# A change to a kernel

A Trainium2 kernel in Tile for eight cores. Each change is traced through the code before it is run; then its result is given, and at the end why.

## The inputs

From the reference program:

~~~python
kernel_name = 'mk_decoder_postln_d1_seqx_r8_7327cc'
~~~

The reference program's inputs, by name, type and shape, before any split over the cores:

~~~text
x: bfloat16 [4, 256, 128]
ctx_1024: bfloat16 [4, 1601, 128]
fside_BxSxS2_0: bfloat16 [4, 256, 1601]
mask_Bx1x1xS2_ff0: bfloat16 [4, 1, 1, 1601]
L0_attn_Wqkv: bfloat16 [384, 128]
L0_attn_Wo: bfloat16 [128, 128]
L0_xattn_Wq: bfloat16 [4, 128, 16, 64]
L0_xattn_Wk: bfloat16 [4, 128, 16, 64]
L0_xattn_Wv: bfloat16 [4, 128, 16, 64]
L0_xattn_Wo: bfloat16 [4, 16, 64, 128]
L0_xattn_Wth: bfloat16 [4, 1, 32]
L0_xattn_bth: bfloat16 [4, 32]
L0_xattn_Wto: bfloat16 [4, 32, 1]
L0_xattn_bto: bfloat16 [4, 1]
L0_xattn_Wf1: bfloat16 [4, 128, 512]
L0_xattn_bf1: bfloat16 [4, 512]
L0_xattn_Wf2: bfloat16 [4, 512, 128]
L0_xattn_bf2: bfloat16 [4, 128]
L0_ffn_Wg: bfloat16 [8, 128]
L0_ffn_W1: bfloat16 [8, 256, 128]
L0_ffn_W2: bfloat16 [8, 128, 256]
L0_ffn_W3: bfloat16 [8, 256, 128]
~~~

## The kernel

This version passes the check below. Parts that the changes do not touch are left out, as marked.

~~~python
import math
import numpy as np
import ml_dtypes
import concourse.bass as bass
import concourse.tile as tile
from concourse import mybir
from concourse.kernels.custom_comms.mesh import tile_mesh_allgather_device, tile_mesh_alltoall_device
BF = mybir.dt.bfloat16
F16 = mybir.dt.float16
F32 = mybir.dt.float32
U16 = mybir.dt.uint16
AF = mybir.ActivationFunctionType
ALU = mybir.AluOpType
AX = mybir.AxisListType
EN = mybir.EngineType
GROUPS = [list(range(8))]
L = 4
NT = 13
T2 = 1601
TL = [128] * 12 + [65]
BA = ("core_a", "core_b")
ALL = ("core_a", "core_b", "hbm")
NACT0 = 11
NPOOL0 = 2
NACT = 3
# ... lines 26 to 40 left out
def _tables():
# ... lines 42 to 46 left out
    for h in range(2):
        a = ang[h * 128:(h + 1) * 128].T
        rope[h, :, 0, :] = np.tile(np.cos(a), (16, 1))
        rope[h, :, 1, :] = np.tile(np.sin(a) * np.where(np.arange(8) % 2 == 0, -1.0, 1.0)[:, None], (16, 1))
# ... lines 51 to 60 left out
def kernel(tc, ins, outs):
    nc = tc.nc
    V, S, P, T = nc.vector, nc.scalar, nc.gpsimd, nc.tensor
# ... lines 64 to 69 left out
    with tc.sbuf_pool(name="c", bufs=1) as C, tc.sbuf_pool(name="w2", bufs=2) as W2, \
            tc.sbuf_pool(name="wk", bufs=4) as WK, tc.psum_pool(name="ps", bufs=1) as PS:
        def ct(shape, dt, name, tag=None):
            return C.tile(shape, dt, name=name, tag=tag or name)
        def ps_s(shape=(128, 1024), dt=F32):
            return PS.tile(list(shape), dt, name="ps_s", tag="s", bufs=2)
        def ps_m(shape=(128, 512), dt=F32):
            return PS.tile(list(shape), dt, name="ps_m", tag="m", bufs=1)
        x_d = ins["x"]
        xo_b = ct([128, 128], BF, "xo_b")
        xk_b = ct([128, 2, 128], BF, "xk_b")
# ... lines 81 to 90 left out
        wown = [WK.tile([128, L, 128], BF, name=f"wown{i}", tag="p", bufs=7) for i in range(4)]
        eown = WK.tile([128, 6, 128], BF, name="eown", tag="p", bufs=7)
        nc.sync.dma_start(out=dist[:], in_=ins["fside_BxSxS2_0"][0])
        wq_d = ins["L0_attn_Wqkv"]
        for i, nm in enumerate(("L0_xattn_Wth", "L0_xattn_bth", "L0_xattn_Wto")):
            a = ins[nm]
            a = a[:, :].flatten() if len(a.shape) == 2 else a[:, :, :].flatten()
            nc.scalar.dma_start(out=par[:, i, :], in_=a.partition_broadcast(128))
        nc.sync.dma_start(out=wqkv[:, 0:3], in_=wq_d[:, :].rearrange("(t p) d -> p t d", p=128))
# ... lines 100 to 102 left out
        for i, nm in enumerate(("Wq", "Wk", "Wv")):
            nc.scalar.dma_start(out=wown[i][:], in_=ins["L0_xattn_" + nm][:, :, :, :].rearrange("l d n h -> d l (n h)"))
        nc.sync.dma_start(out=xo_b[:], in_=x_d[0, bass.ds(hsel * 128, 128), :])
        nc.sync.dma_start(out=rope_q[:], in_=rope_d[bass.ds(hsel, 1)].rearrange("o p c f -> p (o c) f"))
        nc.sync.dma_start(out=rope_k[:], in_=rope_d[:, :, :, :].rearrange("h p c f -> p h c f"))
        nc.sync.dma_start(out=hmask[:], in_=hm_d[:, :])
        nc.sync.dma_start(out=wown[3][:], in_=ins["L0_xattn_Wo"][:, :, :, :].rearrange("l n h d -> (n h) l d"))
        nc.sync.dma_start(out=cmask[:], in_=cm_d[bass.ds(hsel, 1)].rearrange("o p c f -> p (o c) f"))
        nc.sync.dma_start(out=wo_n[:], in_=ins["L0_attn_Wo"][:, :])
        nc.sync.dma_start(out=ctxn[:, 0:12, :], in_=ins["ctx_1024"][0, 0:1536, :].rearrange("(t p) d -> p t d", p=128))
        nc.sync.dma_start(out=ctxn[0:65, 12, :], in_=ins["ctx_1024"][0, 1536:T2, :])
        mk = ins["mask_Bx1x1xS2_ff0"][0, 0, 0, :]
        nc.sync.dma_start(out=eown[:, 0:2, :], in_=ins["L0_ffn_W1"][0].rearrange("(k p) c -> p k c", p=128))
        nc.sync.dma_start(out=eown[:, 2:4, :], in_=ins["L0_ffn_W3"][0].rearrange("(k p) c -> p k c", p=128))
        nc.sync.dma_start(out=eown[:, 4:6, :], in_=ins["L0_ffn_W2"][0].rearrange("c (k h) -> c k h", k=2))
        wf1_t, wf2_t, bf1_t, bf2_t = [[None] * L for _ in range(4)]
        def load_layer(l):
            wf1_t[l] = W2.tile([128, 512], BF, name=f"wf1{l}", tag="wf1")
            nc.sync.dma_start(out=wf1_t[l][:], in_=ins["L0_xattn_Wf1"][l])
            wf2_t[l] = W2.tile([128, 4, 128], BF, name=f"wf2{l}", tag="wf2")
            nc.sync.dma_start(out=wf2_t[l][:], in_=ins["L0_xattn_Wf2"][l].rearrange("(c p) d -> p c d", p=128))
            bf1_t[l] = W2.tile([1, 512], BF, name=f"bf1{l}", tag="bf1")
            bf2_t[l] = W2.tile([1, 128], BF, name=f"bf2{l}", tag="bf2")
            nc.sync.dma_start(out=bf1_t[l][:], in_=ins["L0_xattn_bf1"][l].unsqueeze(0))
            nc.sync.dma_start(out=bf2_t[l][:], in_=ins["L0_xattn_bf2"][l].unsqueeze(0))
        idb = ct([128, 128], BF, "idb")
        idf = ct([128, 128], F32, "idf")
        for t_ in (idb, idf):
            P.memset(t_[:], 0.0)
            P.affine_select(out=t_[:], in_=t_[:], compare_op=ALU.not_equal, fill=1.0, base=0,
                            pattern=[[-1, 128]], channel_multiplier=1)
        P.memset(maskr[:], -1e30)
        nc.sync.dma_start(out=maskr[0:12, :], in_=mk[0:1536].rearrange("(t p) -> t p", p=128))
        nc.sync.dma_start(out=maskr[12:13, 0:65], in_=mk[1536:T2].unsqueeze(0))
        load_layer(0)
        onesf = ct([128, 128], F32, "onesf")
        V.memset(onesf[:], 1.0)
        onesb = ct([128, 128], BF, "onesb")
        V.memset(onesb[:], 1.0)
        half = ct([128, 2], F32, "half")
        V.memset(half[:, 0:1], 0.5)
# ... lines 144 to 148 left out
        RD = ct([128, 102], F32, "RD")
        V.memset(RD[:], 1.0)
        V.memset(RD[:, 16:80], 1e-19)
        lift = ct([128, 1], F32, "lift")
        V.memset(lift[:], 45.0)
        D = ct([128, NT, 128], F16, "D")
# ... lines 155 to 169 left out
        G = ct([128, 32], F32, "G")
        def params(a):
            V.tensor_scalar(absw[:, a], w_[:, a], -1.0, None, ALU.mult)
            V.tensor_tensor(absw[:, a], absw[:, a], w_[:, a], ALU.max)
            V.tensor_scalar(absw[:, a], absw[:, a], 1e-30, None, ALU.max)
            V.reciprocal(stB[:, a], absw[:, a])
            V.tensor_scalar(sB[:, a], w_[:, a], 0.0, 2.0, ALU.is_ge, ALU.mult)
            V.scalar_tensor_tensor(stB[:, a], stB[:, a], -1.0, b_[:, a], ALU.mult, ALU.mult)
            V.tensor_scalar(sB[:, a], sB[:, a], -1.0, None, ALU.add)
            V.tensor_scalar(stB[:, a], stB[:, a], 60000.0, -60000.0, ALU.min, ALU.max)
            V.tensor_tensor(gB[:, a], absw[:, a], o_[:, a], ALU.mult)
            V.tensor_scalar(nstB[:, a], stB[:, a], -1.0, None, ALU.mult)
# ... lines 182 to 184 left out
        def hinge_weights(l):
            hw = W2.tile([128, 8, 128], F16, name=f"hw{l}", tag="hw")
            P.tensor_tensor(
                hw[:].rearrange("p a (q c) -> p a q c", c=32),
                m32[:].unsqueeze(1).unsqueeze(1).to_broadcast([128, 8, 4, 32]),
                G[:, 8 * l:8 * l + 8].unsqueeze(2).unsqueeze(3).to_broadcast([128, 8, 4, 32]), ALU.mult)
            return hw
        def stats(src):
            st = WK.tile([128, 6], F32, name="st", tag="st")
            V.bn_stats(st[:], src)
            mv = WK.tile([128, 2], F32, name="mv", tag="mv")
            V.bn_aggr(mv[:], st[:])
            return mv
        def layernorm(dst, src, filler=None):
            mv = stats(src)
            ve_ = WK.tile([128, 1], F32, name="ve_", tag="ve_")
            V.tensor_scalar(ve_[:], mv[:, 1:2], 1e-5, None, ALU.add)
            rs = WK.tile([128, 1], F32, name="rs", tag="rs")
            P.tensor_tensor(rs[:], ve_[:], half[:, 1:2], ALU.pow)
            if filler:
                filler()
            V.tensor_scalar(dst, src, mv[:, 0:1], rs[:], ALU.subtract, ALU.mult)
        def norm(dst, src, filler=None):
            mv = stats(src)
            sd = WK.tile([128, 1], F32, name="sd", tag="sd")
            P.tensor_tensor(sd[:], mv[:, 1:2], half[:, 0:1], ALU.pow)
            if filler:
                filler()
            rs = WK.tile([128, 1], F32, name="rs", tag="rs")
            V.tensor_scalar(rs[:], sd[:], 1e-6, None, ALU.add)
            V.reciprocal(rs[:], rs[:])
            V.tensor_scalar(dst, src, mv[:, 0:1], rs[:], ALU.subtract, ALU.mult)
        H = ct([128, 32, NT * 128], F16, "H")
        Df = D[:].rearrange("p a b -> p (a b)")
        done = set()
        def hinge(l, k, eng):
            c = 32 * l + k
            done.add(c)
            if eng is S:
                S.activation(H[:, k, :], Df, AF.Relu, bias=nstB[:, c:c + 1], scale=sB[:, c:c + 1])
            else:
                n = 4 if eng is P else 1
                w = NT * 128 // n
                for i in range(n):
                    eng.tensor_scalar(H[:, k, w * i:w * i + w], Df[:, w * i:w * i + w], sB[:, c:c + 1], stB[:, c:c + 1],
                                      ALU.mult, ALU.max)
        def banks(l):
            b = ["a0", "a1", "a2", "m"]
            return b if l % 2 == 0 else b[2:] + b[:2]
        class Bias:
            LO = (0, 512, 1024, 1536)
            def __init__(self, l, order, hw):
                self.l, self.order, self.i = l, order, 0
                self.bank, self.left, self.ready = {}, [8] * 4, []
                self.hw, self.tag = hw, banks(l)
                self.E = W2.tile([128, NT, 128], BF, name=f"E{l}", tag="E", bufs=1)
            def fill(self, n):
                while n > 0 and self.i < len(self.order):
                    c, a = self.order[self.i]
                    if not all(32 * self.l + 4 * a + r in done for r in range(4)):
                        return
                    self.i += 1
                    n -= 1
                    lo = self.LO[c]
                    w = 512 if c < 3 else 128
                    first = c not in self.bank
                    if first:
                        self.bank[c] = PS.tile([128, 512], F32, name=f"bias{c}", tag=self.tag[c])
                    self.left[c] -= 1
                    T.matmul_sparse(self.bank[c][:, 0:w], self.hw[:, a, :], tags[:], H[:, 4 * a:4 * a + 4, lo:lo + w],
                                    start=first, stop=(self.left[c] == 0))
                    if self.left[c] == 0:
                        self.ready.append(c)
            def exps(self, n=4):
                for c in self.ready[:n]:
                    lo = self.LO[c]
                    w = 512 if c < 3 else 128
                    S.activation(self.E[:].rearrange("p a b -> p (a b)")[:, lo:lo + w], self.bank[c][:, 0:w], AF.Exp,
                                 bias=negm[:, self.l:self.l + 1])
                self.ready = self.ready[n:]
        class NoBias:
            def fill(self, n):
                pass
            def exps(self, n=4):
                pass
        x = ct([128, 128], F32, "x")
        def xhatT(src, name, B, n, filler=None, filler2=None):
            xh = WK.tile([128, 128], BF, name=name, tag="xh")
            norm(xh[:], src, filler)
            B.fill(n)
            B.exps(3)
            m = ps_s((128, 128), BF)
            T.transpose(m[:], xh[:], idb[:])
            r = WK.tile([128, 128], BF, name=name + "T", tag="xhT")
            if filler2:
                filler2()
            V.tensor_copy(r[:], m[:])
            return r
        def queries(l, xT_, filler=None):
            qt = ct([128, 16, 128], BF, "qt", "g1")
            pqt = [ps_s((128, 4, 128)) for _ in range(2)]
            for n in range(8):
                T.matmul(pqt[n // 4][:, n % 4, :], AM[l][:, n // 2, n % 2, :], xT_[:], start=True, stop=True)
            if filler:
                filler()
            V.tensor_copy(qt[:, 0:4, :], pqt[0][:])
            S.copy(qt[:, 4:8, :], pqt[1][:])
            def fin(j):
                pq2 = PS.tile([128, 4, 128], F32, name="pq2", tag=banks(l)[3])
                for i in range(4):
                    n = 8 + 4 * j + i
                    T.matmul(pq2[:, i, :], AM[l][:, n // 2, n % 2, :], xT_[:], start=True, stop=True)
                if j == 0:
                    V.tensor_copy(qt[:, 8 + 4 * j:12 + 4 * j, :], pq2[:])
                else:
                    S.copy(qt[:, 8 + 4 * j:12 + 4 * j, :], pq2[:])
            return qt, fin
        def evac(acc, ob, act, l, hf):
            rd = RD[:, 16 + 16 * l + 8 * hf:24 + 16 * l + 8 * hf]
            for i in range(3):
                n = 3 if i < 2 else 2
                V.reciprocal(rd[:, 3 * i:3 * i + n], acc[i][:, 0:n, 128])
            for i in range(3):
                n = 3 if i < 2 else 2
                if i == 1 and act:
                    for j in range(3):
                        S.mul(ob[:, 3 + j, :], acc[i][:, j, 0:128], rd[:, 3 + j:4 + j])
                else:
                    V.tensor_tensor(ob[:, 3 * i:3 * i + n, :], acc[i][:, 0:n, 0:128],
                                    rd[:, 3 * i:3 * i + n].unsqueeze(2).to_broadcast([128, n, 128]), ALU.mult)
        def project(l, hf, oT, py, hd=range(8)):
            for h in range(8):
                n = 8 * hf + hd[h]
                T.matmul(py, oT[:, h, :], AM[l][:, n // 2, 2 + n % 2, :], start=(h == 0), stop=(h == 7))
        def attention(l, qt, fin, B):
            E = B.E
            ps, acc = {}, {}
            X = banks(l)
            def front(u):
                hf, t = divmod(u, NT)
                tl = TL[t]
                s = ps_s()
                for j in range(2):
                    T.matmul(s[0:tl, 512 * j:512 * j + 512], ctxT[:, 128 * t:128 * t + tl],
                             qt[:, 8 * hf + 4 * j:8 * hf + 4 * j + 4, :], start=True, stop=True)
                p = WK.tile([128, 8, 128], BF, name="p", tag="p", bufs=7)
                S.activation(p[0:tl].rearrange("p a b -> p (a b)"), s[0:tl, :], AF.Exp, bias=lift[0:tl, :])
                ps[u] = p
            def mult(u):
                hf, t = divmod(u, NT)
                tl = TL[t]
                eng = P if (u % 2 == 1 and 3 <= u < 24) else V
                eng.tensor_tensor(ps[u][0:tl], ps[u][0:tl], E[0:tl, t, :].unsqueeze(1).to_broadcast([tl, 8, 128]), ALU.mult)
            def back(u):
                hf, t = divmod(u, NT)
                tl = TL[t]
                if t == 0:
                    acc[hf] = [PS.tile([128, 3, 129], F32, name=f"acc{i}", tag=X[(i + 3 * hf) % 4]) for i in range(3)]
                for h in range(8):
                    T.matmul(acc[hf][h // 3][:, h % 3, :], ps[u][0:tl, h, :], ctxe[0:tl, t, :],
                             start=(t == 0 and h % 3 == 0), stop=(t == NT - 1), skip_group_check=True)
                del ps[u]
            more = l + 1 < L
            hw = None
            todo = list(range(26)) if more else []
            def hv_(n):
                for _ in range(n):
                    if todo:
                        hinge(l + 1, todo.pop(0), V)
            hv_(2)
            for u in range(2 * NT):
                front(u)
# ... lines 357 to 366 left out
                if u == 16:
                    ob = WK.tile([128, 8, 128], BF, name="ob", tag="ob", bufs=1)
                    evac(acc[0], ob, False, l, 0)
                    mult(u)
                if u in (3, 6):
                    fin(u // 3 - 1)
                if u == 19:
                    m = PS.tile([128, 8, 128], BF, name="ep", tag=X[2])
                    for h in range(8):
                        T.transpose(m[:, h, :], ob[:, h, :], idb[:])
                    oT = WK.tile([128, 8, 128], BF, name="oT", tag="oT", bufs=1)
                    V.tensor_copy(oT[:, 0:4, :], m[:, 0:4, :])
                    S.copy(oT[:, 4:8, :], m[:, 4:8, :])
                if u == 21:
                    py = PS.tile([128, 128], F32, name="ey", tag=X[2])
                    project(l, 0, oT, py[:])
                    V.tensor_tensor(x[:], x[:], py[:], ALU.add)
                if more and u == 24:
                    hw = hinge_weights(l + 1)
                hv_(0 if u in (0, 1, 2, 15, 16, 17) else (2 if u in (5, 7, 9, 11) else 1))
            hv_(32)
            if more:
                hinge(l + 1, 30, S)
            for u in range(21, 26):
                back(u)
            return acc[1], hw
        todo = {S: list(range(NACT0)), P: [], V: list(range(NACT0 + NPOOL0, 32))}
        for k in range(NACT0, NACT0 + NPOOL0):
            todo[P] += [(k, i) for i in range(8)]
        def hv_(n):
            for _ in range(min(n, len(todo[V]))):
                hinge(0, todo[V].pop(0), V)
        def ha_(n):
            for _ in range(min(n, len(todo[S]))):
                hinge(0, todo[S].pop(0), S)
        def hp_(n):
            for _ in range(min(n, len(todo[P]))):
                k, i = todo[P].pop(0)
                done.add(k)
                w = NT * 128 // 8
                P.tensor_scalar(H[:, k, w * i:w * i + w], Df[:, w * i:w * i + w], sB[:, k:k + 1], stB[:, k:k + 1],
                                ALU.mult, ALU.max)
        MS = tc.manual_schedule(engines={EN.PE, EN.DVE, EN.Activation, EN.Pool})
        MS.__enter__()
        rmx = ct([128, 800], BF, "rmx", "g5")
        rmn = ct([128, 800], BF, "rmn")
        for (r_, op) in ((rmx, ALU.max), (rmn, ALU.min)):
            V.tensor_tensor(r_[:], dist[:, 0:800], dist[:, 800:1600], op)
        params(slice(0, 32))
        pd = [PS.tile([128, 8, 128], BF, name=f"pd{i}", tag=f"a{i}") for i in range(2)]
        for t in list(range(7, 13)) + list(range(7)):
            T.transpose(pd[t // 7][0:TL[t], t % 7, :], dist[:, 128 * t:128 * t + TL[t]], idb[:])
        S.copy(D[:, 7:12, :], pd[1][:, 0:5, :])
        S.copy(D[0:65, 12, :], pd[1][0:65, 5, :])
        V.tensor_copy(D[:, 0:7, :], pd[0][:, 0:7, :])
        hw0 = hinge_weights(0)
        wqT = ct([128, 5, 128], BF, "wqT")
        xT = ct([128, 3, 128], BF, "xT")
        pt = ps_s((128, 16, 128), BF)
        for i in range(5):
            T.transpose(pt[:, i, :], wqkv[:, i, :], idb[:])
        T.transpose(pt[:, 6, :], xk_b[:, 0, :], idb[:])
        T.transpose(pt[:, 7, :], xk_b[:, 1, :], idb[:])
        S.copy(wqT[:], pt[:, 0:5, :])
        S.copy(xT[:, 1:3, :], pt[:, 6:8, :])
        pt2 = PS.tile([128, 128], BF, name="pt2", tag="a2")
        T.transpose(pt2[:], xo_b[:], idb[:])
        S.copy(xT[:, 0, :], pt2[:])
        ha_(1)
        pq = PS.tile([128, 2, 128], F32, name="pq", tag="a0")
        pk = PS.tile([128, 2, 256], F32, name="pk", tag="a1")
# ... lines 438 to 442 left out
        pv = PS.tile([128, 2, 128], F32, name="pv", tag="a2")
        T.matmul(pv[:, 0, :], xT[:, 1, :], wqT[:, 2, :], start=True, stop=True)
        T.matmul(pv[:, 1, :], xT[:, 2, :], wqT[:, 2, :], start=True, stop=True)
        hv_(1)
        hp_(4)
        for (r_, op) in ((rmx, ALU.max), (rmn, ALU.min)):
            V.tensor_tensor(r_[:, 0:400], r_[:, 0:400], r_[:, 400:800], op)
            V.tensor_tensor(r_[:, 0:200], r_[:, 0:200], r_[:, 200:400], op)
            V.tensor_tensor(r_[:, 0:1], r_[:, 0:1], dist[:, 1600:1601], op)
        rg = ct([128, 2], F32, "rg")
        V.tensor_reduce(rg[:, 0:1], rmx[:, 0:200], AX.X, ALU.max)
        V.tensor_reduce(rg[:, 1:2], rmn[:, 0:200], AX.X, ALU.min, negate=True)
        ka = ct([128, 2, 2, 128], F32, "ka", "g5")
# ... lines 456 to 468 left out
        wTs = [WK.tile([128, 6, 128], BF, name=f"wT{i}", tag="p", bufs=7) for i in range(2)]
        S.copy(wTs[0][:], pw[:, 0:6, :])
        def fold(l, dst, ps):
            wT, l3 = wTs[l // 2], 3 * (l % 2)
            for j in range(2):
                a = slice(64 * j, 64 * j + 64)
                T.matmul(ps[:, 4 * j, :], wT[a, l3, :], wT[a, l3 + 1, :], start=True, stop=True)
                T.matmul(ps[:, 4 * j + 1, :], wT[a, l3 + 2, :], wown[3][a, l, :], start=True, stop=True)
        AM = {0: W2.tile([128, 8, 4, 128], BF, name="AM0", tag="AM")}
# ... lines 478 to 480 left out
        S.mul(mine0[:, 0:2, :], pf[:, 0:5:4, :], 0.125)
        S.copy(mine0[:, 2:4, :], pf[:, 1:6:4, :])
        tile_mesh_allgather_device(tc, AM[0][:].rearrange("p r j d -> p r (j d)"), mine0[:].rearrange("p j d -> p (j d)"),
                                   "R p c -> S p R c", replica_groups=GROUPS)
        S.copy(wTs[1][:], pw[:, 6:12, :])
        qm = ct([128, 16, 128], BF, "qm", "g1")
        for h in range(8):
            V.tensor_scalar(qm[:, h, :], qT[:], hmask[:, h:h + 1], None, ALU.mult)
        hp_(2)
        po = PS.tile([128, 16, 9], F32, name="po", tag="m")
        un, sp = [(0, 0), (1, 0), (0, 1), (1, 1)], {}
        def sfront(i):
            kt, hf = un[i]
            s = ps_s()
            for j in range(2):
                T.matmul(s[:, 512 * j:512 * j + 512], kT[:, kt, :],
                         qm[:, 8 * hf + 4 * j:8 * hf + 4 * j + 4, :], start=True, stop=True)
            p = WK.tile([128, 8, 128], BF, name="p", tag="p", bufs=7)
            S.activation(p[:].rearrange("p a b -> p (a b)"), s[:], AF.Exp, scale=1.0 / math.sqrt(8.0))
            sp[i] = p
        def sback(i):
            kt, hf = un[i]
            p = sp.pop(i)
            V.tensor_tensor(p[:], p[:], cmask[:, kt, :].unsqueeze(1).to_broadcast([128, 8, 128]), ALU.mult)
            for h in range(8):
                hh = 8 * hf + h
                T.matmul(po[:, hh, :], p[:, h, :], ve[:, kt, hh, :],
                         start=(i == 0 and h == 0), stop=(kt == 1), skip_group_check=True)
        sfront(0)
        sfront(1)
# ... lines 511 to 521 left out
        sfront(2)
        ha_(1)
        pr = PS.tile([2, 128], F32, name="pr", tag="a2")
        T.transpose(pr[:], rg[:], idf[:])
        sback(0)
        r1 = ct([2, 1], F32, "r1")
        V.tensor_reduce(r1[:], pr[:], AX.X, ALU.max)
        gs = ct([128, 128], F32, "gs")
        V.tensor_tensor(gs[:], gB[:], stB[:], ALU.mult)
        r2 = ct([2, 2], F32, "r2")
        V.tensor_scalar(r2[:], idf[0:2, 0:2], r1[:], None, ALU.mult)
        corr = ct([128, 4], F32, "corr")
        V.tensor_reduce(corr[:, 0:1], gs[:, 0:NACT0], AX.X, ALU.add)
        V.tensor_reduce(corr[:, 1:4], gs[:].rearrange("p (l k) -> p l k", k=32)[:, 1:4, 32 - NACT:32], AX.X, ALU.add)
        sfront(3)
        sback(1)
        pr2 = PS.tile([128, 2], F32, name="pr2", tag="a2")
        T.matmul(pr2[:], onesf[0:2, :], r2[:], start=True, stop=True)
        kn = ct([128, 32], F32, "kn")
        V.tensor_tensor(kn[:], s4[:], st4[:], ALU.mult)
        hv_(1)
        V.tensor_tensor(kn[:], kn[:], m32[:], ALU.mult)
        sback(2)
        cand = ct([128, 3], F32, "cand")
        V.tensor_reduce(cand[:, 0:1], kn[:], AX.X, ALU.add)
        V.tensor_copy(cand[:, 1:2], pr2[:, 0:1])
        V.tensor_scalar(cand[:, 2:3], pr2[:, 1:2], -1.0, None, ALU.mult)
        fc = ct([128, 3, 32], F32, "fc")
        V.tensor_scalar(cand[:, 0:1], cand[:, 0:1], cand[:, 1:2], cand[:, 2:3], ALU.min, ALU.max)
        for i in (1, 2, 0):
            V.scalar_tensor_tensor(fc[:, i, :], s4[:], cand[:, i:i + 1], st4[:], ALU.mult, ALU.max)
        sback(3)
        ha_(2)
        pt3 = PS.tile([128, 128], BF, name="pt3", tag="a2")
        T.transpose(pt3[:], wo_n[:], idb[:])
        woT = ct([128, 128], BF, "woT")
        V.tensor_copy(woT[:], pt3[:])
        hp_(5)
        mrow = ct([16, 1], F32, "mrow")
        V.tensor_reduce(mrow[:], maskr[:], AX.X, ALU.max)
        pm1 = ps_s((1, 16))
        T.transpose(pm1[:], mrow[:], idf[0:16, 0:16])
        mm1 = ct([1, 1], F32, "mm1")
        V.tensor_tensor(fc[:], fc[:], g4[:].unsqueeze(1).to_broadcast([128, 3, 32]), ALU.mult)
        f3 = ct([128, 3], F32, "f3")
        f1 = ct([128, 2], F32, "f1")
        V.tensor_reduce(mm1[:], pm1[:], AX.X, ALU.max, negate=True)
        pm2 = ps_s((128, 1))
        T.matmul(pm2[:], onesf[0:1, :], mm1[:], start=True, stop=True)
        nmx = ct([128, 1], F32, "nmx")
        V.tensor_reduce(f3[:], fc[:], AX.X, ALU.add)
        V.tensor_copy(nmx[:], pm2[:])
        pm3 = PS.tile([128, 16], BF, name="pm3", tag="a0")
        T.transpose(pm3[:], maskr[:], idb[0:16, 0:16])
        wmask = ct([128, 16], F32, "wmask")
        S.activation(wmask[:], pm3[:], AF.Exp, bias=nmx[:])
        rsa = RD[:, 0:16]
        V.reciprocal(rsa[:], po[:, :, 8])
        V.tensor_reduce(f1[:, 0:1], f3[:], AX.X, ALU.max)
        V.tensor_reduce(f1[:, 1:2], f3[:], AX.X, ALU.min, negate=True)
        oa = ct([128, 128], BF, "oa")
        V.tensor_tensor(oa[:].rearrange("p (h c) -> p h c", c=8), po[:, :, 0:8],
                        rsa[:].unsqueeze(2).to_broadcast([128, 16, 8]), ALU.mult)
        ptm = ps_s((128, 128), BF)
        T.transpose(ptm[:], oa[:], idb[:])
        oaT = ct([128, 128], BF, "oaT")
        pr3 = PS.tile([2, 128], F32, name="pr3", tag="a2")
        T.transpose(pr3[:], f1[:], idf[:])
        hv_(1)
        V.tensor_copy(oaT[:], ptm[:])
        py = ps_s((128, 128))
        T.matmul(py[:], oaT[:], woT[:], start=True, stop=True)
        x1 = ct([128, 128], F32, "x1")
        xr = ct([128, 128], F32, "xr")
        ha_(2)
        m1 = ct([2, 4], F32, "m1")
        V.tensor_reduce(m1[:], pr3[:].rearrange("p (l k) -> p l k", l=4), AX.X, ALU.max, negate=True)
        V.tensor_tensor(xr[:], py[:], xo_b[:], ALU.add)
        pr4 = PS.tile([128, 1, 4], F32, name="pr4", tag="a2")
        T.matmul(pr4[:, 0, :], onesf[0:1, :], m1[0:1, :], start=True, stop=True)
        negm = ct([128, 4], F32, "negm")
        layernorm(x1[:], xr[:], lambda: V.tensor_tensor(negm[:], pr4[:, 0, :], corr[:], ALU.add))
        ctxT = ct([128, NT * 128], BF, "ctxT")
        pc = ps_s((128, 16, 128), BF)
        for t in range(NT):
            T.transpose(pc[:, t, 0:TL[t]], ctxn[0:TL[t], t, :], idb[0:TL[t], 0:TL[t]])
        S.copy(ctxT[:, 0:1024], pc[:, 0:8, :].rearrange("p a b -> p (a b)"))
        S.copy(ctxT[:, 1024:T2], pc[:].rearrange("p a b -> p (a b)")[:, 1024:T2])
        ha_(2)
        qt, fin = queries(0, xhatT(x1[:], "xa", NoBias(), 0, lambda: hv_(1), lambda: hv_(1)), lambda: hv_(2))
        ctxe = ct([128, NT, 129], BF, "ctxe")
        V.tensor_copy(ctxe[:, :, 128], wmask[:, 0:NT])
        for t in range(NT):
            (V if t < 6 else P).tensor_scalar(ctxe[0:TL[t], t, 0:128], ctxn[0:TL[t], t, :], wmask[0:TL[t], t:t + 1], None, ALU.mult)
        V.tensor_copy(x[:], x1[:])
        P.tensor_scalar(RD[:, 100:101], cand[:, 1:2], 30000.0, None, ALU.is_le)
        P.tensor_scalar(RD[:, 101:102], cand[:, 2:3], -30000.0, None, ALU.is_ge)
        gapm = ct([128, 2, 16], F32, "gapm", "kn")
        V.tensor_scalar(gapm[:, 0, :], pm3[:], nmx[:], -80.0, ALU.add, ALU.is_ge)
        V.tensor_scalar(gapm[:, 1, :], pm3[:], nmx[:], -230.0, ALU.add, ALU.is_le)
        P.tensor_tensor(RD[:, 84:100], gapm[:, 0, :], gapm[:, 1, :], ALU.add)
        hp_(32)
        mine1 = ct([128, 18, 128], BF, "mine1", "mine1")
        for (l, o) in ((1, 0), (2, 0), (3, 0)):
            pf = ps_s((128, 8, 128))
            fold(l, None, pf)
            S.mul(mine1[:, 4 * l - 4:4 * l - 2, :], pf[:, 0:5:4, :], 0.125)
            S.copy(mine1[:, 4 * l - 2:4 * l, :], pf[:, 1:6:4, :])
        pe = ps_s((128, 16, 128), BF)
        for i in range(6):
            T.transpose(pe[:, i, :], eown[:, i, :], idb[:])
        S.copy(mine1[:, 12:18, :], pe[:, 0:6, :])
        min_d = nc.dram_tensor("own_weights", [128, 18 * 128], BF)
        all_d = nc.dram_tensor("all_weights", [8, 128, 18 * 128], BF)
        nc.sync.dma_start(out=min_d[:, :], in_=mine1[:].rearrange("p a b -> p (a b)"))
        tile_mesh_allgather_device(tc, all_d[:, :, :], min_d[:, :], replica_groups=GROUPS, stream="w")
        ha_(32)
        B = Bias(0, [(c, a) for a in (4, 0, 5, 1, 6, 3, 2, 7) for c in (0, 1, 2, 3)], hw0)
        for _ in range(20):
            B.fill(32)
            hv_(1)
        am0_d = nc.dram_tensor("layer0_weights", [128, 4096], BF)
        nc.sync.dma_start(out=am0_d[:, :], in_=AM[0][:].rearrange("p r j d -> p (r j d)"))
        def load_am(l):
            AM[l] = W2.tile([128, 8, 4, 128], BF, name=f"AM{l}", tag="AM")
            nc.sync.dma_start(out=AM[l][:].rearrange("p r j d -> p r (j d)"),
                              in_=all_d[:, :, 512 * l - 512:512 * l].rearrange("r p c -> p r c"))
        B.fill(32)
        B.exps(1)
        load_am(1)
        order = [(c, a) for c in (0, 1) for a in range(6)] + [(0, 6), (1, 6)] + [(2, a) for a in range(7)] + \
            [(c, 7) for c in (0, 1, 2)] + [(3, a) for a in range(8)]
        if True:
            for l in range(L):
                if l + 1 < L:
                    load_layer(l + 1)
                if l in (1, 2):
                    load_am(l + 1)
                more = l + 1 < L
                acc, hw = attention(l, qt, fin, B)
                B = Bias(l + 1, order, hw) if more else NoBias()
                ob = WK.tile([128, 8, 128], BF, name="ob", tag="ob", bufs=1)
                B.fill(5)
                evac(acc, ob, True, l, 1)
                mt = [ps_s((128, 4, 128), BF) for _ in range(2)]
                oT = WK.tile([128, 8, 128], BF, name="oT", tag="oT", bufs=1)
                hd = (0, 1, 2, 6, 7, 3, 4, 5)
                for h in range(8):
                    T.transpose(mt[h // 4][:, h % 4, :], ob[:, hd[h], :], idb[:])
                V.tensor_copy(oT[:, 0:4, :], mt[0][:])
                S.copy(oT[:, 4:8, :], mt[1][:])
                if more:
                    hinge(l + 1, 31, S)
                    hinge(l + 1, 29, S)
                    hinge(l + 1, 26, V)
                    hinge(l + 1, 27, V)
                B.fill(4)
                py = ps_s((128, 128))
                project(l, 1, oT, py[:], hd)
                V.tensor_tensor(x[:], x[:], py[:], ALU.add)
                if not more:
                    ok = ct([128, 102], F32, "ok", "gs")
                    okn = ct([128, 1], F32, "okn")
                    bad_i = ct([1, 1], mybir.dt.int32, "bad_i")
                def check():
                    V.tensor_scalar(ok[:], RD[:], 1e-30, None, ALU.is_ge)
                    V.tensor_scalar(RD[:, 16:80], RD[:, 16:80], 1e18, None, ALU.mult)
                    V.scalar_tensor_tensor(ok[:], RD[:], 1e10, ok[:], ALU.is_le, ALU.mult, accum_out=okn[:])
                def count():
                    pn = PS.tile([1, 1], F32, name="pn", tag="m")
                    T.matmul(pn[:], okn[:], onesf[:, 0:1], start=True, stop=True)
                    return pn
                def ffn_bias(ph, c0):
                    for c in range(2):
                        T.matmul(ph[:, c, :], bf1_t[l][:, 128 * (c0 + c):128 * (c0 + c) + 128], onesb[0:1, :], start=(c == 0),
                                 stop=False, skip_group_check=True)
                def ffn1(ph, c0):
                    for c in range(2):
                        T.matmul(ph[:, c, :], wf1_t[l][:, 128 * (c0 + c):128 * (c0 + c) + 128], xT_[:], start=False, stop=True,
                                 skip_group_check=True)
                ph = [ps_s((128, 2, 128))]
                ffn_bias(ph[0], 0)
                xT_ = xhatT(x[:], "xf", B, 8, (lambda: hinge(l + 1, 28, V)) if more else check)
                B.fill(1)
                if not more:
                    pn = count()
                ffn1(ph[0], 0)
                ph.append(ps_s((128, 2, 128)))
                ffn_bias(ph[1], 2)
                ffn1(ph[1], 2)
                hs = WK.tile([128, 4, 128], BF, name="hs", tag="hs", bufs=1)
                V.tensor_scalar(hs[:, 0:2, :], ph[0][:], 0.0, None, ALU.max)
                if not more:
                    V.tensor_scalar(bad_i[:], pn[:], 128.0 * 102 - 0.5, None, ALU.is_lt)
                S.activation(hs[:, 2:4, :], ph[1][:], AF.Relu)
                py = ps_s((128, 128))
                B.fill(2)
                T.matmul(py[:], onesb[0:1, :], bf2_t[l][:], start=True, stop=False)
                for c in range(4):
                    T.matmul(py[:], hs[:, c, :], wf2_t[l][:, c, :], start=False, stop=(c == 3))
                if not more:
                    bad = nc.values_load(bad_i[0:1, 0:1], min_val=0, max_val=1)
                V.tensor_tensor(x[:], x[:], py[:], ALU.add)
                if l + 1 < L:
                    xT_ = xhatT(x[:], "xa", B, 12)
                    qt, fin = queries(l + 1, xT_)
                    B.fill(32)
        Hf = H[:].rearrange("p a b -> p (a b)").bitcast(BF)
        def hv(i, inner):
            return Hf[:, 2048 * i:2048 * i + 2048].rearrange("p (a b) -> p a b", b=inner)
        wg = ct([128, 1], BF, "wg")
        nc.sync.dma_start(out=wg[:], in_=ins["L0_ffn_Wg"][0, :].unsqueeze(1))
        w1T, w3T, w2T = hv(3, 128), hv(4, 128), hv(5, 128)
        for i, w_ in enumerate((w1T, w3T, w2T)):
            nc.sync.dma_start(out=w_.rearrange("p (r k) c -> p r (k c)", k=2),
                              in_=all_d[:, :, 1536 + 256 * i:1792 + 256 * i].rearrange("r p c -> p r c"))
        def slow():
            o = [13312]
            def al(n, dt=BF):
                w = n * (2 if dt is F32 else 1)
                o[0] += w
                v = Hf[:, o[0] - w:o[0]]
                return v.bitcast(F32) if dt is F32 else v
            cmn, LB, TMP, LG = al(256, F32), al(1602, F32)[:, 0:T2], al(1602, F32)[:, 0:T2], al(1602, F32)[:, 0:T2]
            nm, den, rr = al(1, F32), al(1, F32), al(1, F32)
# ... lines 747 to 750 left out
            aml = al(4096).rearrange("p (r j d) -> p r j d", j=4, d=128)
            wf1, wf2, hs = al(512), al(512).rearrange("p (c d) -> p c d", d=128), al(512).rearrange("p (c d) -> p c d", d=128)
            bf1, bf2 = al(512)[0:1], al(128)[0:1]
            for kt in range(2):
                m = ps_s((128, 128), BF)
                T.transpose(m[:], cmask[:, kt, :], idb[:])
                V.tensor_scalar(cmn[:, 128 * kt:128 * kt + 128], m[:], -1.0, 1e30, ALU.add, ALU.mult)
            for h in range(16):
                V.tensor_scalar(qh, qT[:], hmask[:, h:h + 1], None, ALU.mult)
                sc_ = ps_s((128, 256))
                T.matmul(sc_[:], qh, kT[:].rearrange("p a b -> p (a b)"), start=True, stop=True)
                V.scalar_tensor_tensor(LG[:, 0:256], sc_[:], 1.0 / math.sqrt(8.0), cmn, ALU.mult, ALU.add)
                V.tensor_reduce(nm, LG[:, 0:256], AX.X, ALU.max, negate=True)
                S.activation(pb[:, 0:256], LG[:, 0:256], AF.Exp, bias=nm, accum_out=den)
                m = ps_s((128, 2, 128), BF)
                for kt in range(2):
                    T.transpose(m[:, kt, :], pb[:, 128 * kt:128 * kt + 128], idb[:])
                V.tensor_copy(PT[:, 0:2, :], m[:])
                po_ = ps_s((128, 8))
# ... lines 770 to 773 left out
            m = ps_s((128, 128), BF)
            T.transpose(m[:], oaf, idb[:])
            V.tensor_copy(oaT2, m[:])
            py = ps_s((128, 128))
            T.matmul(py[:], oaT2, woT[:], start=True, stop=True)
            V.tensor_tensor(xr[:], py[:], xo_b[:], ALU.add)
            layernorm(x1[:], xr[:])
            V.tensor_copy(x[:], x1[:])
# ... lines 782 to 848 left out
        def hf(a, n, dt=BF):
            v = Hf[:, a:a + n]
            return v if dt is BF else v.bitcast(dt)
        hps, us, vs = {}, {}, {}
        def ffn_mm(g):
            h1 = PS.tile([128, 4, 128], F32, name="h1", tag=("a0", "a2")[g % 2])
            h3 = PS.tile([128, 4, 128], F32, name="h3", tag=("a1", "m")[g % 2])
            for (h, w) in ((h1, w1T), (h3, w3T)):
                for c in range(4):
                    T.matmul(h[:, c, :], w[:, 4 * g + c, :], x2T[:, 0:128], start=True, stop=True)
            hps[g] = (h1, h3)
        def ffn_th(g):
            us[g] = hf(16384 + 4096 * g, 1024, F32).rearrange("p (a b) -> p a b", b=128)
            S.activation(us[g], hps[g][0][:], AF.Tanh, scale=0.5)
        def ffn_u(g):
            V.scalar_tensor_tensor(us[g], us[g], 1.0, hps[g][0][:], ALU.add, ALU.mult)
        def ffn_v(g):
            vs[g] = hf(18432 + 4096 * g, 512).rearrange("p (a b) -> p a b", b=128)
            V.tensor_tensor(vs[g], us[g], hps[g][1][:], ALU.mult)
        def before_gather():
            norm(xn[:], x[:])
            V.tensor_tensor(xn[:], xn[:], x1[:], ALU.add)
            layernorm(x2[:], xn[:])
            V.tensor_copy(hl[:, 0, :], x2[:])
            V.tensor_tensor(hl[:, 1, :], x2[:], hl[:, 0, :], ALU.subtract)
# ... lines 874 to 916 left out
        NA = 3
        SEQ = (0, 7, 1, 2, 6, 4, 3, 5)
# ... lines 919 to 951 left out
        for k in range(2):
            ye = PS.tile([128, 4, 128], F32, name="ye", tag=("a0", "a2")[k])
# ... lines 954 to 974 left out
~~~

## The check

Each version is built for the chip and then run in the instruction-level simulator with its race detector on. The run must end, and the outputs must be finite and agree with the reference within bounds. A version can fail by a data race, a semaphore race, a deadlock, NaN or inf, wrong values, a read of memory that it has not written, or a refusal by the build. The simulator fills memory that was never written with NaN and refuses most reads of bytes that still belong to an earlier tile. Tile gives a tile its slot at its first write; tiles of one tag take their slots in the order in which the code first writes them, while other ready work may be reordered; a deadlock over slots is found when the kernel is built. The race detector takes semaphore waits and drains, with what follows from them, as order. Queue order serves between TensorE's matmuls and transposes, except in the row-tile case below; on another engine it does not order a compute instruction's write after an earlier compute instruction's read, whatever the distance. It also counts as data races, when nothing orders them, two engines on one PSUM bank and 32-partition quadrant, reads included; two matmuls from different row tiles of one tiling mode into one bank and quadrant; and two Pool instructions in which different Q7 cores both read or both write the same 16 partitions, the cores being counted from each operand's start partition. A wait on an engine's compute instruction covers its earlier compute instructions. Most reads of SBUF or PSUM bytes last written under another tensor's name are refused, padding included.

## Change 1, to the kernel above

~~~diff
--- before.py
+++ after.py
@@ -115,15 +115,15 @@
         nc.sync.dma_start(out=eown[:, 0:2, :], in_=ins["L0_ffn_W1"][0].rearrange("(k p) c -> p k c", p=128))
         nc.sync.dma_start(out=eown[:, 2:4, :], in_=ins["L0_ffn_W3"][0].rearrange("(k p) c -> p k c", p=128))
         nc.sync.dma_start(out=eown[:, 4:6, :], in_=ins["L0_ffn_W2"][0].rearrange("c (k h) -> c k h", k=2))
-        wf1_t, wf2_t, bf1_t, bf2_t = [[None] * L for _ in range(4)]
+        wf1_t, wf2_t, bf2_t = [[None] * L for _ in range(3)]
+        bf1r = ct([16, 128], BF, "bf1r")
+        nc.sync.dma_start(out=bf1r[:], in_=ins["L0_xattn_bf1"][:, :].rearrange("l (c p) -> (l c) p", p=128))
         def load_layer(l):
             wf1_t[l] = W2.tile([128, 512], BF, name=f"wf1{l}", tag="wf1")
             nc.sync.dma_start(out=wf1_t[l][:], in_=ins["L0_xattn_Wf1"][l])
             wf2_t[l] = W2.tile([128, 4, 128], BF, name=f"wf2{l}", tag="wf2")
             nc.sync.dma_start(out=wf2_t[l][:], in_=ins["L0_xattn_Wf2"][l].rearrange("(c p) d -> p c d", p=128))
-            bf1_t[l] = W2.tile([1, 512], BF, name=f"bf1{l}", tag="bf1")
             bf2_t[l] = W2.tile([1, 128], BF, name=f"bf2{l}", tag="bf2")
-            nc.sync.dma_start(out=bf1_t[l][:], in_=ins["L0_xattn_bf1"][l].unsqueeze(0))
             nc.sync.dma_start(out=bf2_t[l][:], in_=ins["L0_xattn_bf2"][l].unsqueeze(0))
         idb = ct([128, 128], BF, "idb")
         idf = ct([128, 128], F32, "idf")
@@ -294,7 +294,7 @@
                 for i in range(4):
                     n = 8 + 4 * j + i
                     T.matmul(pq2[:, i, :], AM[l][:, n // 2, n % 2, :], xT_[:], start=True, stop=True)
-                if j == 0:
+                if j == 0 or l + 1 == L:
                     V.tensor_copy(qt[:, 8 + 4 * j:12 + 4 * j, :], pq2[:])
                 else:
                     S.copy(qt[:, 8 + 4 * j:12 + 4 * j, :], pq2[:])
@@ -333,7 +333,7 @@
             def mult(u):
                 hf, t = divmod(u, NT)
                 tl = TL[t]
-                eng = P if (u % 2 == 1 and 3 <= u < 24) else V
+                eng = P if (more and u % 2 == 1 and 3 <= u < 24) else V
                 eng.tensor_tensor(ps[u][0:tl], ps[u][0:tl], E[0:tl, t, :].unsqueeze(1).to_broadcast([tl, 8, 128]), ALU.mult)
             def back(u):
                 hf, t = divmod(u, NT)
@@ -376,7 +376,7 @@
                         T.transpose(m[:, h, :], ob[:, h, :], idb[:])
                     oT = WK.tile([128, 8, 128], BF, name="oT", tag="oT", bufs=1)
                     V.tensor_copy(oT[:, 0:4, :], m[:, 0:4, :])
-                    S.copy(oT[:, 4:8, :], m[:, 4:8, :])
+                    (S.copy if more else V.tensor_copy)(oT[:, 4:8, :], m[:, 4:8, :])
                 if u == 21:
                     py = PS.tile([128, 128], F32, name="ey", tag=X[2])
                     project(l, 0, oT, py[:])
@@ -390,7 +390,7 @@
             for u in range(21, 26):
                 back(u)
             return acc[1], hw
-        todo = {S: list(range(NACT0)), P: [], V: list(range(NACT0 + NPOOL0, 32))}
+        todo = {S: list(range(NACT0)), P: [], V: list(range(16, 32)) + list(range(NACT0 + NPOOL0, 16))}
         for k in range(NACT0, NACT0 + NPOOL0):
             todo[P] += [(k, i) for i in range(8)]
         def hv_(n):
@@ -537,6 +537,7 @@
         sback(1)
         pr2 = PS.tile([128, 2], F32, name="pr2", tag="a2")
         T.matmul(pr2[:], onesf[0:2, :], r2[:], start=True, stop=True)
+        hv_(1)
         kn = ct([128, 32], F32, "kn")
         V.tensor_tensor(kn[:], s4[:], st4[:], ALU.mult)
         hv_(1)
@@ -556,6 +557,7 @@
         T.transpose(pt3[:], wo_n[:], idb[:])
         woT = ct([128, 128], BF, "woT")
         V.tensor_copy(woT[:], pt3[:])
+        hv_(1)
         hp_(5)
         mrow = ct([16, 1], F32, "mrow")
         V.tensor_reduce(mrow[:], maskr[:], AX.X, ALU.max)
@@ -570,6 +572,7 @@
         T.matmul(pm2[:], onesf[0:1, :], mm1[:], start=True, stop=True)
         nmx = ct([128, 1], F32, "nmx")
         V.tensor_reduce(f3[:], fc[:], AX.X, ALU.add)
+        hv_(1)
         V.tensor_copy(nmx[:], pm2[:])
         pm3 = PS.tile([128, 16], BF, name="pm3", tag="a0")
         T.transpose(pm3[:], maskr[:], idb[0:16, 0:16])
@@ -594,12 +597,16 @@
         x1 = ct([128, 128], F32, "x1")
         xr = ct([128, 128], F32, "xr")
         ha_(2)
+        hp_(2)
         m1 = ct([2, 4], F32, "m1")
         V.tensor_reduce(m1[:], pr3[:].rearrange("p (l k) -> p l k", l=4), AX.X, ALU.max, negate=True)
         V.tensor_tensor(xr[:], py[:], xo_b[:], ALU.add)
         pr4 = PS.tile([128, 1, 4], F32, name="pr4", tag="a2")
         T.matmul(pr4[:, 0, :], onesf[0:1, :], m1[0:1, :], start=True, stop=True)
         negm = ct([128, 4], F32, "negm")
+        B = Bias(0, [(c, a) for a in (4, 0) for c in (0, 1)] + [(c, a) for a in (5, 1) for c in (0, 1)] +
+                 [(c, a) for a in (4, 0, 5, 1) for c in (2, 3)] + [(c, a) for a in (6, 7, 2, 3) for c in (0, 1, 2, 3)], hw0)
+        B.fill(4)
         layernorm(x1[:], xr[:], lambda: V.tensor_tensor(negm[:], pr4[:, 0, :], corr[:], ALU.add))
         ctxT = ct([128, NT * 128], BF, "ctxT")
         pc = ps_s((128, 16, 128), BF)
@@ -609,6 +616,9 @@
         S.copy(ctxT[:, 1024:T2], pc[:].rearrange("p a b -> p (a b)")[:, 1024:T2])
         ha_(2)
         qt, fin = queries(0, xhatT(x1[:], "xa", NoBias(), 0, lambda: hv_(1), lambda: hv_(1)), lambda: hv_(2))
+        hv_(2)
+        B.fill(12)
+        ha_(1)
         ctxe = ct([128, NT, 129], BF, "ctxe")
         V.tensor_copy(ctxe[:, :, 128], wmask[:, 0:NT])
         for t in range(NT):
@@ -630,13 +640,15 @@
         pe = ps_s((128, 16, 128), BF)
         for i in range(6):
             T.transpose(pe[:, i, :], eown[:, i, :], idb[:])
+        T.transpose(pe[:, 6, 0:16], bf1r[:], idb[0:16, 0:16])
         S.copy(mine1[:, 12:18, :], pe[:, 0:6, :])
+        bf1c = ct([128, 16], F32, "bf1c")
+        S.copy(bf1c[:], pe[:, 6, 0:16])
         min_d = nc.dram_tensor("own_weights", [128, 18 * 128], BF)
         all_d = nc.dram_tensor("all_weights", [8, 128, 18 * 128], BF)
         nc.sync.dma_start(out=min_d[:, :], in_=mine1[:].rearrange("p a b -> p (a b)"))
         tile_mesh_allgather_device(tc, all_d[:, :, :], min_d[:, :], replica_groups=GROUPS, stream="w")
         ha_(32)
-        B = Bias(0, [(c, a) for a in (4, 0, 5, 1, 6, 3, 2, 7) for c in (0, 1, 2, 3)], hw0)
         for _ in range(20):
             B.fill(32)
             hv_(1)
@@ -691,32 +703,26 @@
                     pn = PS.tile([1, 1], F32, name="pn", tag="m")
                     T.matmul(pn[:], okn[:], onesf[:, 0:1], start=True, stop=True)
                     return pn
-                def ffn_bias(ph, c0):
-                    for c in range(2):
-                        T.matmul(ph[:, c, :], bf1_t[l][:, 128 * (c0 + c):128 * (c0 + c) + 128], onesb[0:1, :], start=(c == 0),
-                                 stop=False, skip_group_check=True)
                 def ffn1(ph, c0):
                     for c in range(2):
-                        T.matmul(ph[:, c, :], wf1_t[l][:, 128 * (c0 + c):128 * (c0 + c) + 128], xT_[:], start=False, stop=True,
-                                 skip_group_check=True)
-                ph = [ps_s((128, 2, 128))]
-                ffn_bias(ph[0], 0)
+                        T.matmul(ph[:, c, :], wf1_t[l][:, 128 * (c0 + c):128 * (c0 + c) + 128], xT_[:], start=True, stop=True)
                 xT_ = xhatT(x[:], "xf", B, 8, (lambda: hinge(l + 1, 28, V)) if more else check)
-                B.fill(1)
+                ph = [ps_s((128, 2, 128)) for _ in range(2)]
+                ffn1(ph[0], 0)
+                ffn1(ph[1], 2)
                 if not more:
                     pn = count()
-                ffn1(ph[0], 0)
-                ph.append(ps_s((128, 2, 128)))
-                ffn_bias(ph[1], 2)
-                ffn1(ph[1], 2)
                 hs = WK.tile([128, 4, 128], BF, name="hs", tag="hs", bufs=1)
-                V.tensor_scalar(hs[:, 0:2, :], ph[0][:], 0.0, None, ALU.max)
+                for c in range(2):
+                    V.tensor_scalar(hs[:, c, :], ph[0][:, c, :], bf1c[:, 4 * l + c:4 * l + c + 1], 0.0, ALU.add, ALU.max)
                 if not more:
                     V.tensor_scalar(bad_i[:], pn[:], 128.0 * 102 - 0.5, None, ALU.is_lt)
-                S.activation(hs[:, 2:4, :], ph[1][:], AF.Relu)
+                for c in range(2, 4):
+                    S.activation(hs[:, c, :], ph[1][:, c - 2, :], AF.Relu, bias=bf1c[:, 4 * l + c:4 * l + c + 1])
+                B.fill(1)
                 py = ps_s((128, 128))
+                T.matmul(py[:], onesb[0:1, :], bf2_t[l][:], start=True, stop=False)
                 B.fill(2)
-                T.matmul(py[:], onesb[0:1, :], bf2_t[l][:], start=True, stop=False)
                 for c in range(4):
                     T.matmul(py[:], hs[:, c, :], wf2_t[l][:, c, :], start=False, stop=(c == 3))
                 if not more:
~~~

### Trace

1. The diff, hunk by hunk.
 - Constants: `bf1_t` and tag `bf1` go. `bf1r` [16,128] BF is loaded once on the SP queue.
 - `fin`: on the last layer, j=1 is evacuated by V instead of S (tag `banks(l)[3]`).
 - `mult`: the last layer never uses P.
 - oT's upper half is copied by V on the last layer.
 - `todo[V]` becomes 16..31, then 13..15.
 - `hv_(1)` is added after pr2, after woT and after f3. `hp_(2)` is added after `ha_(2)`.
 - `B = Bias(0, ...)` with a new order moves ahead of the x1 layernorm, with `B.fill(4)` there. It touches tags a0 and a1.
 - After `queries(0, ...)` come `hv_(2)`, `B.fill(12)` and `ha_(1)`. These touch a0, a1, a2 and m.
 - `pe[:, 6, 0:16]` gets bf1r transposed, and `bf1c` [128,16] F32 is copied from it. The old `B =` goes.
 - FFN: the bias matmuls go. The bias is applied at evacuation, and fills are reordered.

2. bf1 layout. `"l (c p) -> (l c) p"` with p=128 gives row 4l+c. The transpose of [16,128] with `idb[0:16, 0:16]` gives [128,16], both BF. `pe` takes 4 KiB, two banks. Index 6 covers bytes 1536 to 1567 of the first bank, beside indices 0 to 5. The new transpose clears bits only, and nothing accumulates there. The write is 16 two-byte elements, an even run on a 4-byte boundary, so each lands in place. Column 4l+c of bf1c is what the FFN reads: l=0 reads 0..3, l=3 reads 12..15. `S.copy(bf1c...)` writes under that name before any layer. Closed.

3. FFN matmuls. Both `ffn1` columns groups use start=True in one bank. The second `first_mm` clears has_written over the bank but not the data, as the Trainium skill's PSUM page states. Each group is a single matmul, so nothing is lost. The F32 [128,1] bias is a legal pointer scalar on V and on S. For V, `(x + b) max 0` is relu(x + b). Slots of tag s: m of xhatT, then ph[0] and ph[1], then py. Py needs the slot of ph[0] or of ph[1]; the readers of ph[0] on V need ffn1, bf1c, the slot of tag hs (last read by PE matmuls ahead of ffn1) and earlier V work. The final layer's V reading of pn needs `count()`, which the PE issues before py. Closed.

4. Last-layer engine changes. V may read PSUM and write SBUF BF, so the copies of pq2 and of m are legal. `more` is assigned in `attention` before any `mult` call in the printed loop, although lines 357 to 366 are left out. Fewer P multiplications also remove P accesses. Closed for the printed lines.

5. Bias order count. The first list gives (0,4), (1,4), (0,0), (1,0). The next gives four entries with a=5,1 and c=0,1. Then come eight with c=2,3, then sixteen with a=6,7,2,3. That is 32 in all, eight per c, matching `left = [8] * 4`. Every a appears once per c. Closed.

6. Does `B.fill(4)` emit anything at its new place? It checks `done`. The printed V calls before it are: after pv (16), after pr2 (17), within kn (18), after woT (19), after f3 (20), before the oaT copy (21). So a=4, which needs 16..19, is done. The printed S calls before it are `ha_(1)`, `ha_(1)`, `ha_(2)`, `ha_(2)`, giving 0..5, so a=0 is done. Left-out lines can only add to `done`. All four matmuls are emitted, the first being (c=0, a=4).

7. Which slots do they take? `banks(0)` is `["a0", "a1", "a2", "m"]`, so c=0 creates `bias0` under tag a0 and c=1 creates `bias1` under a1. The PS pool has bufs=1 for these. The printed last holder of a0 before this is `pm3 = PS.tile([128, 16], BF, name="pm3", tag="a0")`. The question is whether all readers of pm3 come before bias0's first write.

8. Readers of pm3. First is `S.activation(wmask[:], pm3[:], AF.Exp, bias=nmx[:])`, which is early. Next are `V.tensor_scalar(gapm[:, 0, :], pm3[:], nmx[:], -80.0, ...)` and the same for `gapm[:, 1, :]`. Both stand after the ctxe block, so they follow `queries(0, ...)` and the new `B.fill(12)`. The diff does not move them. Before the change bias0 was created after `ha_(32)`, beyond both gapm reads, so the slot was free in time. Now `bias0`'s first write stands ahead of them.

9. Can V reach gapm while the PE waits? `tc.manual_schedule(engines={EN.PE, EN.DVE, EN.Activation, EN.Pool})` is entered earlier, with no exit in the printed lines before this point, so PE and V follow the written order. Walk the PE: pr4 matmul; bias0 (0,4), needing slot a0, held by pm3; behind it the rest of fill(4), the ctxn transposes into pc, and xhatT's `T.transpose(m[:], xh[:], idb[:])`. Walk V: xr add, layernorm with the negm filler, norm for "xa" with `hv_(1)`, the second `hv_(1)`, then `V.tensor_copy(r[:], m[:])`, which needs that transpose. Next come the qt evacuation needing the eight query matmuls, `hv_(2)`, ctxe, and only then gapm.

10. The ring closes. The bias0 matmul waits for pm3's release. The release waits for the gapm reads on V. Those stand behind `V.tensor_copy(r[:], m[:])`. That copy waits for the transpose, which stands behind the bias0 matmul on the PE. Could pm3's slot be freed after wmask? A release depends on every accessor of the tile, and the gapm reads are accessors. Could gapm be hoisted? Only without the manual order, because its own operands nmx and pm3 are ready early. With DVE in the manual set it stays put. The suspicion leads to a failure.

11. Remaining tags. In a1, pk's visible successors do not reach past the new place, though lines 438 to 521 are partly left out. a2 holds pr4, read by the negm filler ahead of `B.fill(12)`. m holds po, read by rsa and oa before fill(4). bias3 then holds m until its exponential, and `fin` uses `banks(0)[3]`, which is m, only inside attention. None of these adds a ring in the printed lines. H rows 13..15 are now last on V, and the 20 trips of `hv_(1)` still cover them.

12. Weighing. The bf1, FFN and engine changes close. The early Bias tile on tag a0 against the late gapm reads of pm3 forms a slot cycle under fixed PE and DVE order. It is independent of timing and is met when the kernel is built, before any value is computed. The forecast is a deadlock over the slot of tag a0.

Verdict before the run: it deadlocks (chance of passing: 4 in 100).

### Result

The version deadlocked.

~~~text
concourse.bass_interp.DeadlockException: Deadlock detected!
Tile wf12_1292 (needed by I-1293, InstDMACopy from kernel.py::123) is waiting for a slot of tag 'wf1' of pool 'w2' (bufs=2); all of that tag's slots are held by wf10_163, wf11_705.
Tile wf22_1294 (needed by I-1295, InstDMACopy from kernel.py::125) is waiting for a slot of tag 'wf2' of pool 'w2' (bufs=2); all of that tag's slots are held by wf20_165, wf21_707.
Tile bf22_1296 (needed by I-1297, InstDMACopy from kernel.py::127) is waiting for a slot of tag 'bf2' of pool 'w2' (bufs=2); all of that tag's slots are held by bf20_167, bf21_709.
Tile bias0_526 (needed by I-527, InstMatmultSparse from kernel.py::254) is waiting for a slot of tag 'a0' of pool 'ps' (bufs=1); all of that tag's slots are held by pm3_495.
If the tiles on a line above must be live at the same time, raise bufs= for their tag or give some of them another tag.
Core 0, ins I-529, InstMatmultSparse from kernel.py::254 deadlocked waiting for instruction I-527, InstMatmultSparse from kernel.py::254 to start in instruction I-529
Core 0, ins I-530, InstMatmultSparse from kernel.py::254 deadlocked waiting for instruction I-527, InstMatmultSparse from kernel.py::254 to start in instruction I-530
Core 0, ins I-544, InstMatmult from kernel.py::614 deadlocked waiting for instruction I-531, InstMatmultSparse from kernel.py::254 to start in instruction I-544
Core 0, ins I-545, InstMatmult from kernel.py::614 deadlocked waiting for instruction I-544, InstMatmult from kernel.py::614 to start in instruction I-545
Core 0, ins I-546, InstMatmult from kernel.py::614 deadlocked waiting for instruction I-544, InstMatmult from kernel.py::614 to start in instruction I-546
Core 0, ins I-547, InstMatmult from kernel.py::614 deadlocked waiting for instruction I-5
~~~

## Trying a fix

Steps 8 to 10 found it: bias0_526, needed by I-527, waits for tag a0 held by pm3_495, whose gapm readers stand behind that matmul. The wf12, wf22 and bf22 lines follow from the stall. Both reads must precede B.fill(4); beside wmask their operands exist. The message is cut.

~~~diff
--- before.py
+++ after.py
@@ -579,4 +579,7 @@
         wmask = ct([128, 16], F32, "wmask")
         S.activation(wmask[:], pm3[:], AF.Exp, bias=nmx[:])
+        gapm = ct([128, 2, 16], F32, "gapm", "kn")
+        V.tensor_scalar(gapm[:, 0, :], pm3[:], nmx[:], -80.0, ALU.add, ALU.is_ge)
+        V.tensor_scalar(gapm[:, 1, :], pm3[:], nmx[:], -230.0, ALU.add, ALU.is_le)
         rsa = RD[:, 0:16]
         V.reciprocal(rsa[:], po[:, :, 8])
@@ -627,7 +630,4 @@
         P.tensor_scalar(RD[:, 100:101], cand[:, 1:2], 30000.0, None, ALU.is_le)
         P.tensor_scalar(RD[:, 101:102], cand[:, 2:3], -30000.0, None, ALU.is_ge)
-        gapm = ct([128, 2, 16], F32, "gapm", "kn")
-        V.tensor_scalar(gapm[:, 0, :], pm3[:], nmx[:], -80.0, ALU.add, ALU.is_ge)
-        V.tensor_scalar(gapm[:, 1, :], pm3[:], nmx[:], -230.0, ALU.add, ALU.is_le)
         P.tensor_tensor(RD[:, 84:100], gapm[:, 0, :], gapm[:, 1, :], ALU.add)
         hp_(32)
~~~

All readers of pm3 now stand before bias0's first write, so a0 is released. The tag kn is free at the new place, since kn was last read by the reduction into cand[:, 0:1]. The first sixteen bias matmuls have their rows of H, and pr4 and po are read before bias2 and bias3 need a2 and m. Left-out uses of bf1_t or of the fills' order are the remaining risk. Chance of passing: 85 in 100.

The patched version passed the check.

The run confirms the cure in the simulator, not on a chip. Both `gapm` reads stay, only earlier on V, and nothing of the change is given up. "Both reads must precede B.fill(4)" is too strong: placed between the x1 `layernorm` and the `queries(0, ...)` line they would also run while the PE waits, since nothing V needs up to there stands behind `bias0`. That place was not run.

## Why change 1 failed

The rule is Tile's: a slot is released only after every accessor of its tile, and a tag with bufs=1 has no second slot. `tc.manual_schedule` keeps the PE and V in written order, so neither can pass its stalled work. Before the change `bias0` was first written after `ha_(32)`, behind both `gapm` reads and all the PE work that V needs to reach them.

On a chip. The build stops while the instructions are being ordered, so no program exists and nothing reaches a chip.

The trace in hindsight. The forecast was right. Steps 7 to 10 decided it.

Step 9 is inexact where its walk of V has the qt evacuation needing the eight query matmuls: V copies only `pqt[0]`, which the first four write, and S copies `pqt[1]`. Those four also stand behind `bias0` on the PE, so the ring is unchanged.

Step 11's a1 check rested partly on left-out lines. The patched version keeps the early fills and passes, which settles that doubt and those on bf1c, the FFN evacuation and the last-layer engine changes for the simulator.

To carry over. When a tile's first write is moved earlier under a manual schedule, find every access to the tile whose slot it must take (with bufs=1, the tag's previous holder). Check that none stands on its engine behind work that waits, directly or through another engine, for an instruction queued behind the moved one.
